# A change to a kernel

A Trainium2 kernel in raw Bass. Each change is traced through the code before it is run; then its result is given, and at the end why.

## The inputs

From the reference program:

~~~python
kernel_name = 'mk_conv_seq_d2_conv_nhwc768_r4_295d19'
~~~

The reference program's inputs, by name, type and shape:

~~~text
x: float32 [1, 48, 48, 192]
L0_conv_qkv_w: float32 [192, 576]
L0_conv_qkv_b: float32 [576]
L0_conv_proj_w: float32 [192, 192]
L0_conv_proj_b: float32 [192]
L0_conv_rel_pos_h: float32 [95, 16]
L0_conv_rel_pos_w: float32 [95, 16]
L0_conv_ln1_g: float32 [192]
L0_conv_ln1_b: float32 [192]
L0_conv_ln2_g: float32 [192]
L0_conv_ln2_b: float32 [192]
L0_conv_mlp_w1: float32 [192, 768]
L0_conv_mlp_b1: float32 [768]
L0_conv_mlp_w2: float32 [768, 192]
L0_conv_mlp_b2: float32 [192]
L1_conv_g1: float32 [192]
L1_conv_be1: float32 [192]
L1_conv_g2: float32 [192]
L1_conv_be2: float32 [192]
L1_conv_w1: float32 [8, 24, 24, 2]
L1_conv_b1: float32 [8, 24, 2]
L1_conv_w2: float32 [8, 24, 24, 2]
L1_conv_b2: float32 [8, 24, 2]
L1_conv_fc1_w: float32 [192, 768]
L1_conv_fc1_b: float32 [768]
L1_conv_fc2_w: float32 [768, 192]
L1_conv_fc2_b: float32 [192]
~~~

## The kernel

This version passes the check below. Parts that the changes do not touch are left out, as marked.

~~~python
from contextlib import ExitStack
import concourse.bass as bass
from concourse import mybir
F32 = mybir.dt.float32
F16 = mybir.dt.float16
ALU = mybir.AluOpType
ACT = mybir.ActivationFunctionType
AX = mybir.AxisListType.X
ds = bass.ds
S = 48
N = S * S
C = 192
C2 = C // 2
NH = 12
HD = C // NH
SCALE = HD ** -0.5
T = 96
NT = N // T
CT = 4
NC = NT // CT
CW = CT * T
HID = 4 * C
HM = HID // 128
KT = N // 128
QW = 2 * CW
NQ = N // QW
STEPS = NQ * KT
GS = STEPS // NQ
MP = 5
# ... lines 30 to 36 stand in the diff
BS = C // NB
R3 = S // 3
NV = 9
QR = 3 * HD + 4 * R3
# ... lines 41 to 44 left out
def rounds(eng, count, body):
    body(0)
    with eng.Fori(1, count) as c:
# ... lines 48 to 54 stand in the diff
    if not (isinstance(count, int) and count <= 0):
        eng.wait_ge(sem, count)
def norm_chunk(dve, nc, src, stats, mv, rstd, dst, sem, n, dst_free):
    dve.nop(nofuse=True)
    for t in range(CT):
        ins = nc.vector.bn_stats(stats[:, t, :], src[:, t, :])
    ins.then_inc(sem["stats"], 1)
    dve.wait_ge(sem["stats"], n + 1)
    dve.nop(nofuse=True)
    for t in range(CT):
        ins = nc.vector.bn_aggr(mv[:, t, :], stats[:, t, :])
    ins.then_inc(sem["mean"], 1)
    dve.wait_ge(sem["mean"], n + 1)
    nc.vector.tensor_scalar(rstd[:, 0, :], mv[:, :, 1], EPS, None, ALU.add).then_inc(sem["var"], 1)
    dve.wait_ge(sem["rstd"], n + 1)
    dst_free()
    for t in range(CT):
        ins = nc.vector.tensor_scalar(dst[:, t, :], src[:, t, :], mv[:, t, 0:1], rstd[:, 1, t:t + 1],
                                      ALU.subtract, ALU.mult)
    ins.then_inc(sem["out"], 1)
def norm_root(pool, nc, rstd, sem, n):
    pool.wait_ge(sem["var"], n + 1)
    nc.gpsimd.tensor_tensor(rstd[:, 1, :], rstd[:, 0, :], rstd[:, 2, :], ALU.pow).then_inc(sem["rstd"], 1)
def build(nc, d, out):
    ctx = ExitStack()
    with ctx:
        def sb(name, shape, dt=F32, where=ctx):
            return where.enter_context(nc.sbuf_tensor(name, shape, dt))
        def sem(name):
            return ctx.enter_context(nc.semaphore(name))
        def norm_sems(name):
            return {k: sem(f"{name}_{k}") for k in ("stats", "mean", "var", "rstd", "out")}
# ... lines 87 to 91 left out
        attn = sb("attn", [T, NT, C])
        v_all = sb("v_all", [128, NH, KT, HD])
        w_qkv = sb("w_qkv", [C2 + 1, 2, 3 * C])
        w_proj = sb("w_proj", [C2, 2, C])
# ... lines 96 to 98 left out
        gain = [sb(f"gain{i}", [C2, 2]) for i in range(3)]
        shift = [sb(f"shift{i}", [C2, 2]) for i in range(3)]
        rows = sb("rows", [T, 5, C])
# ... lines 102 to 107 left out
        f_w = sb("f_w", [C2, 2, 2, 2, C2])
        f_wn = sb("f_wn", [C2, 2, C2])
# ... lines 110 to 112 left out
        xh2 = [sb(f"xh{i}", [T, CT, C]) for i in range(2)]
        stats = sb("stats", [T, CT, 6])
        mv = sb("mv", [T, CT, 2])
        rstd = sb("rstd", [T, 3, CT])
# ... lines 117 to 122 left out
        with ExitStack() as r:
            khl = sb("khl", [C2, 2, 4, 2, CW], F16, r)
            rel = [sb(f"rel{i}", [S, S, S], F32, r) for i in range(2)]
            rel_hi = [sb(f"rel_hi{i}", [S, S, S], F16, r) for i in range(2)]
            xnt = [sb(f"xnt{i}", [C2 + 1, 2, CW], F32, r) for i in range(2)]
            xnk = [sb(f"xnk{i}", [C2 + 1, 2, CW], F32, r) for i in range(2)]
            xin2 = [xin, sb("xin1", [T, CT, C], F32, r)]
        with ExitStack() as r:
            stage = [sb(f"stage{i}", [128, NG, N], F16, r) for i in range(2)]
        with ExitStack() as r:
# ... lines 133 to 140 stand in the diff
        with ExitStack() as r:
            v_ext = sb("v_ext", [128, 2, KT, 32], F32, r)
            prob = sb("prob", [128, 4, QW], F32, r)
            o_sb = sb("o_sb", [128, 2, CW], F32, r)
# ... lines 145 to 151 left out
        h1 = sb("h1", [T, CT, C])
# ... lines 153 to 156 left out
        y_sb = sb("y_sb", [T, CT, C])
        f_in = sb("f_in", [2 * S, 2, KG, C])
        at_c = sb("at_c", [T, CT, C])
        at_t = sb("at_t", [C2, 2, CW])
        xb = sb("xb", [T, CT, C])
        ps = ctx.enter_context(nc.psum_tensor("ps", [128, 8, 512], F32))
# ... lines 163 to 165 left out
        fw_neg = sem("fw_neg")
# ... lines 167 to 184 left out
        q48_in = sem("q48_in")
        op_ps = sem("op_ps")
# ... lines 187 to 193 stand in the diff
        wk_ok = sem("wk_ok")
        rel_pair = sem("rel_pair")
# ... lines 196 to 198 left out
        unit_ok = sem("unit_ok")
# ... lines 200 to 204 left out
        o_ok = sem("o_ok")
        den_ok = sem("den_ok")
        at_ok = sem("at_ok")
        at_ps = sem("at_ps")
        att_ok = sem("att_ok")
        xr_in = sem("xr_in")
# ... lines 211 to 221 stand in the diff
        r3_ok = sem("r3_ok")
        fw_ps = sem("fw_ps")
        u_ok = sem("u_ok")
# ... lines 225 to 228 left out
        f1_ps = sem("f1_ps")
        fa_ok = sem("fa_ok")
        fr_ok = sem("fr_ok")
        f2_ps = sem("f2_ps")
# ... lines 233 to 235 left out
        fi_ps = sem("fi_ps")
        fu_ok = sem("fu_ok")
        fu_out = sem("fu_out")
# ... lines 239 to 244 stand in the diff
        y_out = sem("y_out")
        block = ctx.enter_context(nc.Block())
# ... lines 247 to 250 left out
        def load(eng, dst, src):
            eng.dma_start(dst, src, allow_slow_non_contiguous=True).then_inc(consts, 16)
            NCONST[0] += 16
        def load_consts(eng):
# ... lines 255 to 272 left out
            for r in range(2):
                load(eng, f_b2[r * S:(r + 1) * S, :], d["f_b2"][r:r + 1, :].to_broadcast([S, C]))
            eng.wait_ge(fw_zero, 1)
            for layer in range(2):
                for b in range(NB):
                    p0 = (b % 4) * BS
                    load(eng, f_w[p0:p0 + BS, layer, b // 4, :, p0:p0 + BS],
                         d["f_w"][layer, :, b].rearrange("r k o -> k r o"))
# ... lines 281 to 286 stand in the diff
                k = x // 6 * 5 + x % 6 + LEAD
# ... lines 288 to 294 stand in the diff
                    at[2 * q * GS + 11].append(("out", q - 1, 0))
            return at
        def is_at(n, head):
            return isinstance(n, int) and n == head
        def units_of(n):
            return units(is_at(n, 0), is_at(n, NH - 1))
        def flat(n):
            return [u for x in range(2 * STEPS) for u in units_of(n)[x]]
        before = [("max", 0, k) for k in range(GU)] + [("max", 1, k) for k in range(LEAD)]
        before.insert(GU + 5, ("mt", 0, 0))
        U_HEAD = len(flat(1))
        U_ALL = len(before) + len(flat(0)) + (NH - 2) * U_HEAD + len(flat(NH - 1)) + 1
        PAIRS = STEPS // 2
        def units_before(n):
# ... lines 309 to 320 stand in the diff
                wait_used(sp, ln1["out"], c - 1)
                sp.dma_start(xin2[c % 2][:, :, :], x_t[:, c * CT:(c + 1) * CT, :]).then_inc(x_in[c % 2], 16)
            def load_q48(c):
                sp.wait_ge(kq_out[c % 2], 64 * (c // 2 + 1))
                for r, part in enumerate((0, 1, 0)):
                    sp.dma_start(q48[r * HD:(r + 1) * HD, :, c * CW:(c + 1) * CW],
# ... lines 327 to 359 left out
            def load_k(n, p):
                for r, part in enumerate((0, 0, 1)):
                    sp.dma_start(ka[r * HD:(r + 1) * HD, p, :],
                                 kq_d[0, part:part + 1, ds(n * HD, HD), :].rearrange("o p t -> (o p) t"))\
                      .then_inc(k_in[p], 16)
# ... lines 365 to 379 left out
            def m_through_dram(n, p, q, count):
# ... lines 381 to 384 left out
                sp.dma_start(qv[QR:QR + 1, b, :, :],
                             m_d[b:b + 1, :].unsqueeze(1).to_broadcast([1, NV, QW])).then_inc(qv_in[b], 16)
            def period(n, p):
                last = is_at(n, NH - 1)
# ... lines 389 to 398 left out
                sp.wait_ge(s_ps, n * STEPS + (NQ - 1) * GS)
                load_qv(n + 1, 0, 1 - p)
                m_through_dram(n + 1, 1 - p, 0, units_to(n, "mt", NQ))
            for s in range(4):
                g, ab = s // 2, s % 2
# ... lines 404 to 418 stand in the diff
            sp.dma_start(w_dn[1][:, :, :], d["L1_conv_fc2_w"].rearrange("(k p) n -> p k n", p=128)).then_inc(w1_in, 16)
            m_through_dram(0, 0, 0, before.index(("mt", 0, 0)) + 1)
# ... lines 421 to 423 left out
            rounds(sp, NH // 2 - 1, two_periods)
            period(NH - 2, 0)
            period(NH - 1, 1)
            def load_xr(c):
                wait_used(sp, xb_ok, c)
                sp.dma_start(xin[:, :, :], x_t[:, ds(c * CT, CT), :]).then_inc(xr_in, 16)
            u1_t = u1_d.rearrange("(t a) r k c -> (a r k) t c", a=2)
            u2_t = u2_d.rearrange("(t a) r k c -> (a r k) t c", a=2)
            def store_u1(c):
                sp.wait_ge(u_ok, c + 1)
                sp.dma_start(u1_t[:, ds(c * CT, CT), :], u_sb[:, :, :]).then_inc(u_out, 16)
# ... lines 435 to 443 left out
            def f_load(g):
                for r in range(2):
                    sp.dma_start(f_in[r * S:(r + 1) * S, g % 2, :, :],
                                 u1_d[:, r, ds(g * KG, KG), :]).then_inc(f_in_ok[g % 2], 16)
            def f_store(g):
                sp.wait_ge(fu_ok, g + 1)
                for r in range(2):
                    sp.dma_start(u2_d[:, r, ds(g * KG, KG), :],
                                 f_u[r * S:(r + 1) * S, :, :]).then_inc(fu_out, 16)
# ... lines 453 to 459 left out
            sp.wait_ge(fu_out, 32 * G)
            def load_u2(c):
                wait_used(sp, iw_ps, c)
                sp.dma_start(u_sb[:, :, :], u2_t[:, ds(c * CT, CT), :]).then_inc(u2_in, 16)
# ... lines 464 to 470 stand in the diff
            sp.wait_ge(y_out, 16 * NC)
        @block.gpsimd
        def _(pool):
            nc.gpsimd.memset(rstd[:, 2, :], -0.5).then_inc(exponent, 1)
            pool.wait_ge(exponent, 1)
            for i in range(2):
                nc.gpsimd.memset(xnk[i][C2:C2 + 1, :, :], 1.0)
                ins = nc.gpsimd.memset(xnt[i][C2:C2 + 1, :, :], 1.0)
            ins.then_inc(ones_row, 1)
            pool.wait_ge(ones_row, 1)
            nc.gpsimd.memset(f_w[:, :, :, :, :], 0.0).then_inc(fw_zero, 1)
# ... lines 482 to 486 left out
            nc.gpsimd.tensor_copy(stat[1][0:S, :, 0:HD],
                                  esel[:, 0:HD].unsqueeze(1).to_broadcast([S, S, HD])).then_inc(stat_sel, 1)
# ... lines 489 to 499 left out
            pool.wait_ge(v_ok, 3 * NC)
            def copy_v(n, p):
                nc.gpsimd.tensor_copy(v_ext[:, p, :, 0:HD],
                                      v_all[:, ds(n, 1), :, :].rearrange("p o j c -> p (o j) c")).then_inc(v_in, 1)
# ... lines 504 to 510 left out
            def residual(c):
                pool.wait_ge(xr_in, 16 * (c + 1))
                wait_used(pool, x1_ok, c)
# ... lines 514 to 538 stand in the diff
            act.dma_start(rel[1][:, :, :], d["c_rel_w"]).then_inc(rel_in, 16)
            act.dma_start(esel[:, :], d["c_esel"]).then_inc(rel_in, 16)
            act.wait_ge(first_in, FIRST)
            nc.scalar.activation(w_qkv[0:C2, :, C:2 * C], w_qkv[0:C2, :, C:2 * C], ACT.Copy, scale=SCALE)
            nc.scalar.activation(w_qkv[C2:C2 + 1, 1, C:2 * C], w_qkv[C2:C2 + 1, 1, C:2 * C], ACT.Copy,
                                 scale=SCALE).then_inc(wk_ok, 1)
            def in_key_order(x):
                return x.rearrange("p (j a b) -> p a j b", j=3, b=R3)
            def gain_bias(c):
                act.wait_ge(t1_ps, c + 1)
                wait_used(act, v_ps, c - 1)
                for k in range(2):
                    nc.scalar.activation(xnt[c % 2][0:C2, k, :], ps[0:C2, k, 0:CW], ACT.Identity,
                                         bias=shift[0][:, k:k + 1], scale=gain[0][:, k:k + 1])
                    nc.scalar.activation(in_key_order(xnk[c % 2][0:C2, k, :]),
                                         ps[0:C2, k, 0:CW].rearrange("p (a j b) -> p a j b", j=3, b=R3),
                                         ACT.Identity, bias=shift[0][:, k:k + 1],
                                         scale=gain[0][:, k:k + 1]).then_inc(xnt_ok, 1)
# ... lines 557 to 560 left out
            for c in range(NC):
# ... lines 562 to 564 left out
                for i in range(4):
                    act.wait_ge(kq_ps, 4 * c + i + 1)
                    nc.scalar.activation(khl[:, c % 2, i, 0, :], ps[0:C2, 2 + i, 0:CW], ACT.Copy).then_inc(kq_hi, 1)
            def op_hi_of(i, ab, par, first):
# ... lines 569 to 571 left out
                nc.scalar.activation(tmp16[:, par, :].rearrange("p (a b) -> p a b", a=2),
                                     ps[:, 2 * par:2 * par + 2, 0:NG * S], ACT.Copy,
                                     scale=mask[:, ab:ab + 1]).then_inc(op_hi, 1)
            for par in range(4):
                op_hi_of(par, 0, par, True)
            for s in range(4):
# ... lines 578 to 583 stand in the diff
                    if not (is_at(n, 0) and s < 4):
                        act.wait_ge(pv_ps, n * PAIRS + (s - 4) // 2 + 1)
                    nc.scalar.activation(prob[:, s4(p, s), :].rearrange("p (a b) -> p a b", a=2),
                                         ps[:, 3 + 2 * (s % 2):5 + 2 * (s % 2), 0:CW],
                                         ACT.Exp).then_inc(p_ok, 1)
                    if s == 1 and not is_at(n, 0):
# ... lines 590 to 595 stand in the diff
                if q == 2:
                    act.wait_ge(unit_ps, units_to(n, "out", 0))
                elif q == 1 and not is_at(n, 0):
                    act.wait_ge(unit_ps, units_to(n, "out", -1))
# ... lines 600 to 605 stand in the diff
                period(2 * i, 0)
                period(2 * i + 1, 1)
# ... lines 608 to 629 stand in the diff
                    if m == 2:
                        between()
                    act.wait_ge(sems["up_ps"], c * HM + m + 1)
                    nc.scalar.activation(hid[:, m, :], ps[:, m % 2, 0:CW], ACT.Gelu,
                                         bias=b_up[i][:, m:m + 1]).then_inc(sems["act"], 1)
            def spectrum(c):
                act.wait_ge(fw_ps, c + 1)
                wait_used(act, u_out, 16 * c)
                nc.scalar.activation(u_sb[:, :, :].rearrange("p (a b) c -> p a (b c)", a=2),
# ... lines 639 to 670 stand in the diff
                            f_a[:, k, :, r, :],
                            ps[0:C2, 2 + k, r * KG * S:(r + 1) * KG * S].rearrange("p (k h) -> p k h", h=S),
                            ACT.Relu, bias=f_b1[:, r, k:k + 1])
                ins.then_inc(fa_ok, 1)
# ... lines 675 to 679 left out
            def block1(c, more):
                gelus(c, 1, up1, lambda: None)
                if more:
                    norm_transposed(c + 1, 1, t4_ps, xn4_ok)
# ... lines 684 to 686 left out
        def _(pe):
            def mm(o, l, r, start=True, stop=True):
                return nc.tensor.matmul(o, l, r, start=start, stop=stop)
            def transposes(src, bank):
                for k in range(2):
                    for t in range(CT):
                        ins = nc.tensor.transpose(ps[0:C2, bank + k, t * T:(t + 1) * T],
                                                  src[:, t, k * C2:(k + 1) * C2], ident[0:T, 0:T])
                return ins
# ... lines 696 to 727 left out
            def op_tile(s, i, tile, par, first):
# ... lines 729 to 731 left out
                for j in range(2):
# ... lines 733 to 738 left out
                    ins = mm(ps[:, 2 * par + j, 0:NG * S].rearrange("p (n w) -> p n w", n=NG),
                             stat[ab][0:S, ds(r, 1), :].rearrange("p o m -> p (o m)"), q)
                ins.then_inc(op_ps, 1)
            for s in range(4):
# ... lines 743 to 746 left out
                with pe.Fori(1 if s == 0 else 0, S // 8) as i:
# ... lines 748 to 754 stand in the diff
                hp, q = (p + other) % 2, group % NQ
# ... lines 756 to 762 stand in the diff
                    mm(ps[:, slot, 0:end - w], qc[0:HD + 2 * S, hp, qt * 128:(qt + 1) * 128],
                       kc[0:HD + 2 * S, hp, w:end]).then_inc(unit_ps, 1)
                elif kind == "mt":
                    pe.wait_ge(mx_red, n * NQ + group + 1)
                    nc.tensor.transpose(ps[0:GT, slot, 0:128], mx[:, q * GT:(q + 1) * GT], ident[:, :])\
                      .then_inc(unit_ps, 1)
                else:
                    pe.wait_ge(o_ok, n * NQ + group + 1)
                    for t in range(2 * CT):
                        ins = mm(ps[0:T, slot, t * (HD + 1):(t + 1) * (HD + 1)],
# ... lines 773 to 784 stand in the diff
                if j == 0 and (s >= 2 or not is_at(n, 0)):
# ... lines 786 to 789 left out
                ins = mm(ps[:, 3 + 2 * (s % 2) + j, 0:CW], ka[0:QR + 1, p, k0:k0 + 128],
                         qv[0:QR + 1, (p + q) % 2, v, j * CW:(j + 1) * CW])
                if j == 1:
                    ins.then_inc(s_ps, 1)
            def values(n, p, s):
                q = s // GS
                pe.wait_ge(p_ok, n * STEPS + s + 2)
                if s % GS == 0 and not (is_at(n, 0) and q == 0):
                    pe.wait_ge(o_ok, n * NQ + q)
                for e in range(2):
                    for j in range(2):
                        r = 32 * (2 * e + j)
                        ins = nc.tensor.matmul(ps[r:r + 32, 7, 0:CW], v_ext[:, p, (s + e) % GS, :],
                                               prob[:, s4(p, s + e), j * CW:(j + 1) * CW],
                                               start=(s % GS == 0), stop=(s % GS == GS - 2),
                                               tile_position=(0, r))
                ins.then_inc(pv_ps, 1)
            def period(n, p):
                at, u = units_of(n), 0
# ... lines 809 to 814 stand in the diff
                for s in range(0, STEPS, 2):
# ... lines 816 to 831 left out
            with pe.Fori(1, NH // 2 - 1) as i:
# ... lines 833 to 835 left out
            half[0] = None
# ... lines 837 to 859 stand in the diff
                    if m == 2:
                        between()
                    if m >= 2:
                        pe.wait_ge(sems["act"], c * HM + m - 1)
                    else:
                        wait_used(pe, sems["act"], c * HM)
                    for k in range(2):
                        ins = mm(ps[:, m % 2, 0:CW], w_up[i][:, k, m * 128:(m + 1) * 128],
                                 xnt_all[:, k, ds(c * CW, CW)], start=(k == 0), stop=(k == 1))
                    ins.then_inc(sems["up_ps"], 1)
            def down(c, i, sems):
                pe.wait_ge(sems["act"], (c + 1) * HM)
                wait_used(pe, sems["sum"], c)
                for t in range(CT):
                    for m in range(HM):
                        ins = mm(ps[0:T, 2 + t // 2, (t % 2) * C:(t % 2 + 1) * C],
                                 hid[:, m, t * T:(t + 1) * T], w_dn[i][:, m, :],
                                 start=(m == 0), stop=(m == HM - 1))
                ins.then_inc(sems["dn_ps"], 1)
            def dft(c):
                pe.wait_ge(h1_ok, c + 1)
                for j in range(2):
                    ins = mm(ps[0:4 * KF, 6 + j, 0:2 * C], dft_w[:, :],
                             h1[:, 2 * j:2 * j + 2, :].rearrange("p t c -> p (t c)"))
# ... lines 884 to 893 stand in the diff
                if not is_at(c, 0):
# ... lines 895 to 905 stand in the diff
            def transform(g):
                pe.wait_ge(f_in_ok[g % 2], 32 * (g // 2 + 1))
                wait_used(pe, fx_ok, g)
                for k in range(2):
                    for f in range(KG):
                        ins = mm(ps[0:C2, k, f * 2 * S:(f + 1) * 2 * S], f_in[:, g % 2, f, k * C2:(k + 1) * C2],
                                 dft_h[:, 0, :])
                ins.then_inc(fh_ps, 1)
            def layer1(g):
                pe.wait_ge(fx_ok, g + 1)
                wait_used(pe, fa_ok, g)
                for k in range(2):
                    for r in range(2):
# ... lines 919 to 921 left out
                        ins = mm(o, f_wn[:, k, :] if r == 0 else w_i, f_x[:, k, :, 1 - r, :], start=False)
                ins.then_inc(f1_ps, 1)
            def layer2(g):
                pe.wait_ge(fr_ok, g + 1)
                wait_used(pe, fu_ok, g)
                for f in range(KG):
                    for k in range(2):
                        o = ps[0:2 * S, 4 + f // 2, (f % 2) * C + k * C2:(f % 2) * C + (k + 1) * C2]
                        mm(o, f_a[:, k, f, :, :].rearrange("p r h -> p (r h)"), f_w[:, 1, k, 0, :], stop=False)
                        ins = mm(o, f_r[:, k, f, :, :].rearrange("p r h -> p (r h)"), f_w[:, 1, k, 1, :],
# ... lines 932 to 959 left out
            def block1(c, more):
                up(c, 1, up1, xn4_ok, lambda: inverse_w(c + 1) if more else None)
                down(c, 1, up1)
                if more:
                    norm_transposed(c + 1, ln4, t4_ps)
# ... lines 965 to 970 left out
        def _(dve):
# ... lines 972 to 1006 left out
            for p in range(2):
                dve.wait_ge(kq_out[p], 64 * NC // 2)
            dve.wait_ge(stat_done, 4)
            for s in range(4):
                if s >= 2:
                    dve.wait_ge(q_out[s % 2], 16)
                base = s * S // 2
# ... lines 1014 to 1019 stand in the diff
                dve.wait_ge(unit_ps, count + 1)
                if kind == "max":
                    if k == 0:
                        wait_used(dve, mx_red, 0 if is_at(n, 0) and group < NQ else n * NQ + group - 2)
                    nc.vector.tensor_reduce(mx_p[:, q * GT + k // MP, k % MP:k % MP + 1], ps[:, slot, 0:min(MW, N - k % MP * MW)], AX,
                                            ALU.max).then_inc(unit_ok, 1)
                    if k == GU - 1:
                        dve.wait_ge(unit_ok, count + 1)
                        nc.vector.tensor_reduce(mx[:, q * GT:(q + 1) * GT], mx_p[:, q * GT:(q + 1) * GT, :], AX,
                                                ALU.max).then_inc(mx_red, 1)
                elif kind == "mt":
                    if not (is_at(n, 0) and group == 0):
                        dve.wait_ge(m_out, 16 * (n * NQ + group))
                    nc.vector.tensor_scalar(mneg[:, :], ps[0:GT, slot, 0:128], -1.0, None,
                                            ALU.mult).then_inc(unit_ok, 1)
                else:
                    o = ps[0:T, slot, 0:2 * CT * (HD + 1)].rearrange("p (t c) -> p t c", c=HD + 1)
                    head = n - 1 if group < 0 else n
                    dve.wait_ge(unit_ok, count)
                    nc.vector.reciprocal(rden[:, :], o[:, :, HD]).then_inc(den_ok, 1)
                    dve.wait_ge(den_ok, n * NQ + group + 1)
                    nc.vector.tensor_tensor(attn[:, 2 * CT * q:2 * CT * (q + 1), ds(head * HD, HD)],
                                            o[:, :, 0:HD], rden[:, :].unsqueeze(2).to_broadcast([T, 2 * CT, HD]),
# ... lines 1043 to 1048 stand in the diff
            period(0, 0)
            period(1, 1)
            with dve.Fori(1, NH // 2 - 1) as i:
                period(2 * i, 0)
# ... lines 1053 to 1093 stand in the diff
                nc.vector.tensor_tensor(f_y[:, 0:4, :].rearrange("p (a b) c -> p a b c", a=2),
                                        ps[0:2 * S, 4:6, 0:2 * C].rearrange("p a (b c) -> p a b c", b=2),
                                        f_b2[:, :].unsqueeze(1).unsqueeze(1).to_broadcast([2 * S, 2, 2, C]), ALU.add)
                nc.vector.tensor_tensor(f_y[:, 4, :], ps[0:2 * S, 6, 0:C], f_b2[:, :], ALU.add).then_inc(fy_ok, 1)
# ... lines 1098 to 1104 stand in the diff
                dve.wait_ge(iw_ps, c + 1)
                x3_c = x1[:, ds(c * CT, CT), :]
                nc.vector.tensor_tensor(x3_c.rearrange("p (a b) c -> p a (b c)", a=2), ps[0:T, 6:8, 0:2 * C],
                                        r3[:, ds(c * CT, CT), :].rearrange("p (a b) c -> p a (b c)", a=2),
                                        ALU.add).then_inc(x3_ok, 1)
                dve.wait_ge(x3_ok, c + 1)
                norm_chunk(dve, nc, x3_c, stats, mv, rstd, xh2[0], ln4, c,
                           lambda: wait_used(dve, t4_ps, c))
# ... lines 1113 to 1119 stand in the diff
_FLAT = ("L0_conv_qkv_w", "L0_conv_proj_w", "L0_conv_proj_b", "L0_conv_ln1_g", "L0_conv_ln1_b", "L0_conv_ln2_g",
         "L0_conv_ln2_b", "L0_conv_mlp_w1", "L0_conv_mlp_b1", "L0_conv_mlp_w2", "L0_conv_mlp_b2", "L1_conv_g1",
         "L1_conv_be1", "L1_conv_g2", "L1_conv_be2", "L1_conv_fc1_w", "L1_conv_fc1_b", "L1_conv_fc2_w",
         "L1_conv_fc2_b")
def constants():
# ... lines 1125 to 1138 left out
    row, col = rh % R3 == x, rw % R3 == x
# ... lines 1140 to 1191 left out
~~~

## The check

Each version is built for the chip and then run in the instruction-level simulator with its race detector on. The run must end, and the outputs must be finite and agree with the reference within bounds. A version can fail by a data race, a semaphore race, a deadlock, NaN or inf, wrong values, a read of memory that it has not written, or a refusal by the build. The simulator fills memory that was never written with NaN and refuses most reads of bytes that still belong to an earlier tile. The race detector takes semaphore waits and drains, with what follows from them, as order. Queue order serves between TensorE's matmuls and transposes, except in the row-tile case below; on another engine it does not order a compute instruction's write after an earlier compute instruction's read, whatever the distance. It also counts as data races, when nothing orders them, two engines on one PSUM bank and 32-partition quadrant, reads included; two matmuls from different row tiles of one tiling mode into one bank and quadrant; and two Pool instructions in which different Q7 cores both read or both write the same 16 partitions, the cores being counted from each operand's start partition. A wait on an engine's compute instruction covers its earlier compute instructions. Most reads of SBUF or PSUM bytes last written under another tensor's name are refused, padding included.

## Change 1, to the kernel above

~~~diff
--- before.py
+++ after.py
@@ -30,7 +30,7 @@
 MW = 464
 GT = KT // NQ
 GU = GT * MP
-LEAD = 20
+LEAD = 15
 NG = 6
 KF = S // 2 + 1
 NB = 8
@@ -48,7 +48,8 @@
         body(c)
 def chunks(eng, body):
     body(0, True)
-    with eng.Fori(1, NC - 1) as c:
+    body(1, True)
+    with eng.Fori(2, NC - 1) as c:
         body(c, True)
     body(NC - 1, False)
 def wait_used(eng, sem, count):
@@ -133,8 +134,9 @@
             x1 = sb("x1", [T, NT, C], F32, r)
             xnt_all = sb("xnt_all", [C2, 2, N], F32, r)
             r3 = sb("r3", [T, NT, C], F32, r)
-        qc, ka, kc = (sb(n, [128, 2, N], F16) for n in ("qc", "ka", "kc"))
+        qc, kc = (sb(n, [128, 2, N], F16) for n in ("qc", "kc"))
         qv = sb("qv", [128, 2, NV, QW], F16)
+        ka = sb("ka", [128, 2, N], F16)
         with ExitStack() as r:
             q48 = sb("q48", [128, NH, N], F16, r)
             stat = [sb(f"stat{i}", [128, S, 128], F16, r) for i in range(2)]
@@ -187,7 +189,7 @@
         op_hi = sem("op_hi")
         op_out = sem("op_out")
         q_out = [sem("q_out0"), sem("q_out1")]
-        onehot_in = sem("onehot_in")
+        onehot_in = [sem("onehot_in_k"), sem("onehot_in_c")]
         c_in = [sem("c_in0"), sem("c_in1")]
         k_in = [sem("k_in0"), sem("k_in1")]
         qv_in = [sem("qv_in0"), sem("qv_in1")]
@@ -211,11 +213,12 @@
         xb_ok = sem("xb_ok")
         pr_ps = sem("pr_ps")
         x1_ok = sem("x1_ok")
+        x1b_ok = sem("x1b_ok")
         ln2 = norm_sems("ln2")
         t2_ps = sem("t2_ps")
         xn2_ok = sem("xn2_ok")
-        up0 = {k: sem(f"mlp0_{k}") for k in ("up_ps", "act", "dn_ps", "sum", "out")}
-        up1 = {k: sem(f"mlp1_{k}") for k in ("up_ps", "act", "dn_ps", "sum", "out")}
+        up0 = {k: sem(f"mlp0_{k}") for k in ("up_ps", "act", "dn_ps", "sum")}
+        up1 = {k: sem(f"mlp1_{k}") for k in ("up_ps", "act", "dn_ps", "sum")}
         ln3 = norm_sems("ln3")
         h1_mul = sem("h1_mul")
         h1_ok = sem("h1_ok")
@@ -239,6 +242,7 @@
         u2_in = sem("u2_in")
         iw_ps = sem("iw_ps")
         x3_ok = sem("x3_ok")
+        x3b_ok = sem("x3b_ok")
         ln4 = norm_sems("ln4")
         t4_ps = sem("t4_ps")
         xn4_ok = sem("xn4_ok")
@@ -281,6 +285,7 @@
         def wait_consts(eng):
             eng.wait_ge(consts, ALL_CONSTS)
         ALL_CONSTS = 16 * (2 + 1 + 4 + 2 + 5 + 4 + 1 + 2 + 2 * NB)
+        GROUP_K = LEAD % 5 + 5
         def units(first, last):
             at = {x: [] for x in range(2 * STEPS)}
             for x in range(2 * STEPS):
@@ -288,7 +293,7 @@
                 if x % 6 < 5:
                     if not (last and k // GU >= NQ - 1):
                         at[x].append(("max", k // GU + 1, k % GU))
-                elif k % GU == 5 and not (last and k // GU >= NQ):
+                elif k % GU == GROUP_K and not (last and k // GU >= NQ):
                     at[x].append(("mt", k // GU, 0))
             for q in range(NQ):
                 if not (first and q == 0):
@@ -309,12 +314,16 @@
             return len(before) + (0 if is_at(n, 0) else n * U_HEAD - 1)
         def units_to(n, kind, group):
             return units_before(n) + [u[:2] for u in flat(n)].index((kind, group)) + 1
+        FREE_BANK = 2
         def ring_slot(n, p, u):
+            if is_at(n, NH - 1) and flat(n)[u][:2] == ("out", 1):
+                return FREE_BANK
             return (len(before) + (0 if is_at(n, 0) else p * U_HEAD - 1) + u) % RING
         def s4(p, s):
             return (p * STEPS + s) % 4
         RING = 3
         assert U_HEAD % RING == 0 and MW * (MP - 1) < N <= MW * MP <= 512 * MP
+        AT_SLOT, PROJECT_SLOT, NORM_SLOT = 64, 72, 92
         @block.sync
         def _(sp):
             def load_x(c):
@@ -404,15 +413,16 @@
                 if s == 3:
                     sp.wait_ge(q_out[0], 32)
                     for p in range(2):
-                        sp.dma_start(ka[3 * HD:QR + 1, p, :], d["c_onehot"]).then_inc(onehot_in, 16)
-                        sp.dma_start(kc[HD:HD + 2 * S, p, :], d["c_onehot_c"]).then_inc(onehot_in, 16)
+                        sp.dma_start(kc[HD:HD + 2 * S, p, :], d["c_onehot_c"]).then_inc(onehot_in[1], 16)
                     sp.wait_ge(q_out[1], 16)
                     load_c(0, 0)
-                    load_k(0, 0)
                 sp.wait_ge(op_out, (s + 1) * S // 2)
                 sp.dma_start(q_d[ab, g * NG:(g + 1) * NG].rearrange("n p t -> p n t"),
                              stage[s % 2][:, :, :]).then_inc(q_out[s % 2], 16)
             sp.wait_ge(q_out[1], 32)
+            for p in range(2):
+                sp.dma_start(ka[3 * HD:QR + 1, p, :], d["c_onehot"]).then_inc(onehot_in[0], 16)
+            load_k(0, 0)
             load_qv(0, 0, 0)
             load_c(1, 1)
             sp.dma_start(w_up[1][:, :, :], d["L1_conv_fc1_w"].rearrange("(k p) n -> p k n", p=C2)).then_inc(w1_in, 16)
@@ -464,7 +474,7 @@
             def block1(c, more):
                 if more:
                     load_u2(c + 1)
-                sp.wait_ge(up1["out"], c + 1)
+                sp.wait_ge(up1["sum"], c + 1)
                 sp.dma_start(out_t[:, ds(c * CT, CT), :], y_sb[:, :, :]).then_inc(y_out, 16)
             load_u2(0)
             chunks(sp, block1)
@@ -514,25 +524,25 @@
                 nc.gpsimd.tensor_tensor(xb[:, :, :], xin[:, :, :],
                                         rows[:, 0:1, :].to_broadcast([T, CT, C]), ALU.add).then_inc(xb_ok, 1)
                 norm_root(pool, nc, rstd, ln2, c)
+                bias_into(c, 1, ln2, x1b_ok)
+            def bias_into(c, row, norm, done):
+                pool.wait_ge(norm["out"], c + 1)
+                x1_c = x1[:, ds(c * CT, CT), :]
+                nc.gpsimd.tensor_tensor(x1_c, x1_c, rows[:, row:row + 1, :].to_broadcast([T, CT, C]),
+                                        ALU.add).then_inc(done, 1)
             def block0(c, more):
                 if more:
                     residual(c + 1)
                 norm_root(pool, nc, rstd, ln3, c)
-                pool.wait_ge(ln3["out"], c + 1)
-                wait_used(pool, fw_ps, c)
-                nc.gpsimd.tensor_tensor(h1[:, :, :], xh2[1][:, :, :],
-                                        rows[:, 2:3, :].to_broadcast([T, CT, C]), ALU.mult).then_inc(h1_mul, 1)
-                pool.wait_ge(h1_mul, c + 1)
-                nc.gpsimd.tensor_tensor(h1[:, :, :], h1[:, :, :],
-                                        rows[:, 3:4, :].to_broadcast([T, CT, C]), ALU.add).then_inc(h1_ok, 1)
                 pool.wait_ge(h1_ok, c + 1)
                 nc.gpsimd.tensor_tensor(r3[:, ds(c * CT, CT), :], h1[:, :, :], y_sb[:, :, :],
                                         ALU.add).then_inc(r3_ok, 1)
             residual(0)
             chunks(pool, block0)
-            def round_9(c):
+            def block1(c):
                 norm_root(pool, nc, rstd, ln4, c)
-            rounds(pool, NC, round_9)
+                bias_into(c, 4, ln4, x3b_ok)
+            rounds(pool, NC, block1)
         @block.scalar
         def _(act):
             act.dma_start(rel[0][:, :, :], d["c_rel_h"]).then_inc(rel_in, 16)
@@ -578,6 +588,19 @@
                 with act.Fori(s * S // 8 + (s == 0), (s + 1) * S // 8) as i:
                     for par in range(4):
                         op_hi_of(4 * i + par, s % 2, par, False)
+            def attn_chunk(c):
+                wait_used(act, at_ps, c)
+                nc.scalar.activation(at_c[:, :, :], attn[:, ds(c * CT, CT), :], ACT.Copy).then_inc(at_ok, 1)
+            def attn_transposed(c, bank=4):
+                act.wait_ge(at_ps, c + 1)
+                wait_used(act, pr_ps, c)
+                nc.scalar.activation(at_t[:, :, :], ps[0:C2, bank:bank + 2, 0:CW], ACT.Copy).then_inc(att_ok, 1)
+            def norm_transposed(c, i, ps_sem, done, bank=4):
+                act.wait_ge(ps_sem, c + 1)
+                for k in range(2):
+                    nc.scalar.activation(xnt_all[:, k, ds(c * CW, CW)], ps[0:C2, bank + k, 0:CW], ACT.Identity,
+                                         bias=shift[1 + i][:, k:k + 1], scale=gain[1 + i][:, k:k + 1])\
+                      .then_inc(done, 1)
             def period(n, p):
                 for s in range(STEPS):
                     act.wait_ge(s_ps, n * STEPS + s + 1)
@@ -590,6 +613,14 @@
                         out_group(n - 1, 1 - p, NQ - 1)
                     elif s % GS == 1 and s > 1:
                         out_group(n, p, s // GS - 1)
+                    if is_at(n, NH - 1):
+                        if s == AT_SLOT // 2 - 3:
+                            act.wait_ge(unit_ok, units_to(n, "out", 0))
+                            attn_chunk(0)
+                        if s == AT_SLOT // 2 + 1:
+                            attn_transposed(0, 0)
+                        if s == NORM_SLOT // 2 + 1:
+                            norm_transposed(0, 0, t2_ps, xn2_ok, 0)
             def out_group(n, p, q):
                 par = (NQ * p + q) % 2
                 act.wait_ge(pv_ps, n * PAIRS + (q + 1) * (GS // 2))
@@ -600,6 +631,8 @@
                 elif q == 0 and not is_at(n, 0):
                     act.wait_ge(unit_ps, units_to(n - 1, "out", 1))
                 nc.scalar.activation(o_sb[:, par, :], ps[:, 7, 0:CW], ACT.Copy).then_inc(o_ok, 1)
+            wait_consts(act)
+            nc.scalar.activation(f_wn[:, :, :], f_w[:, 0, :, 1, :], ACT.Copy, scale=-1.0).then_inc(fw_neg, 1)
             period(0, 0)
             period(1, 1)
             with act.Fori(1, NH // 2 - 1) as i:
@@ -608,22 +641,6 @@
             period(NH - 2, 0)
             period(NH - 1, 1)
             out_group(NH - 1, 1, NQ - 1)
-            wait_consts(act)
-            nc.scalar.activation(f_wn[:, :, :], f_w[:, 0, :, 1, :], ACT.Copy, scale=-1.0).then_inc(fw_neg, 1)
-            act.wait_ge(unit_ok, U_ALL)
-            def attn_chunk(c):
-                wait_used(act, at_ps, c)
-                nc.scalar.activation(at_c[:, :, :], attn[:, ds(c * CT, CT), :], ACT.Copy).then_inc(at_ok, 1)
-            def attn_transposed(c):
-                act.wait_ge(at_ps, c + 1)
-                wait_used(act, pr_ps, c)
-                nc.scalar.activation(at_t[:, :, :], ps[0:C2, 4:6, 0:CW], ACT.Copy).then_inc(att_ok, 1)
-            def norm_transposed(c, i, ps_sem, done):
-                act.wait_ge(ps_sem, c + 1)
-                for k in range(2):
-                    nc.scalar.activation(xnt_all[:, k, ds(c * CW, CW)], ps[0:C2, 4 + k, 0:CW], ACT.Identity,
-                                         bias=shift[1 + i][:, k:k + 1], scale=gain[1 + i][:, k:k + 1])\
-                      .then_inc(done, 1)
             def gelus(c, i, sems, between):
                 wait_used(act, sems["dn_ps"], c)
                 for m in range(HM):
@@ -639,32 +656,31 @@
                                      ps[0:4 * KF, 6:8, 0:2 * C], ACT.Copy).then_inc(u_ok, 1)
             def block0(c, more):
                 if more:
+                    if is_at(c, 1):
+                        act.wait_ge(unit_ok, U_ALL)
                     attn_chunk(c + 1)
                 gelus(c, 0, up0, lambda: attn_transposed(c + 1) if more else None)
                 if more:
                     norm_transposed(c + 1, 0, t2_ps, xn2_ok)
                 if not is_at(c, 0):
                     spectrum(c - 1)
-            attn_chunk(0)
-            attn_transposed(0)
-            norm_transposed(0, 0, t2_ps, xn2_ok)
             chunks(act, block0)
             spectrum(NC - 1)
             def f_transformed(g):
                 act.wait_ge(fh_ps, g + 1)
-                act.wait_ge(f1_ps, g)
+                wait_used(act, f1_ps, g)
                 nc.scalar.activation(f_x[:, :, :, :, :].rearrange("p a k r h -> p a (k r h)"),
                                      ps[0:C2, 0:2, 0:KG * 2 * S], ACT.Copy).then_inc(fx_ok, 1)
             def f_inverse(g):
                 act.wait_ge(fi_ps, g + 1)
-                act.wait_ge(fu_out, 32 * g)
+                wait_used(act, fu_out, 32 * g)
                 nc.scalar.activation(f_u[:, 0:4, :].rearrange("p (a b) c -> p a (b c)", a=2),
                                      ps[0:2 * S, 4:6, 0:2 * C], ACT.Copy)
                 nc.scalar.activation(f_u[:, 4, :], ps[0:2 * S, 6, 0:C], ACT.Copy).then_inc(fu_ok, 1)
             f_transformed(0)
             for g in range(G):
                 act.wait_ge(f1_ps, g + 1)
-                act.wait_ge(f2_ps, g)
+                wait_used(act, f2_ps, g)
                 for k in range(2):
                     for r in range(2):
                         ins = nc.scalar.activation(
@@ -748,7 +764,7 @@
                     for par in range(4):
                         op_tile(s, 4 * i + par, 4 * i + par + base, par, False)
             pe.wait_ge(op_out, 2 * S)
-            pe.wait_ge(onehot_in, 64)
+            pe.wait_ge(onehot_in[1], 32)
             def ring_unit(n, p, unit, count, slot):
                 kind, group, k = unit
                 other = group // NQ % 2 if group > 0 else 0
@@ -756,7 +772,8 @@
                 if kind == "max" and q == 0 and k == 0:
                     pe.wait_ge(c_in[hp], 128 * (heads_like(n, p) + 1 + (p if other else 0)))
                 if not (isinstance(count, int) and count < RING):
-                    pe.wait_ge(unit_ok, count - RING + 1)
+                    ends = is_at(n, NH - 1) and kind == "out" and group > 0
+                    pe.wait_ge(unit_ok, count - (0 if ends else RING - 1))
                 if kind == "max":
                     qt, w = q * GT + k // MP, k % MP * MW
                     end = min(w + MW, N)
@@ -773,12 +790,27 @@
                                  o_sb[:, (NQ * p + group) % 2, (t % CT) * T:(t % CT + 1) * T],
                                  sel[:, t // CT, :])
                     ins.then_inc(unit_ps, 1)
+            def attn_transposed(c, bank=4):
+                pe.wait_ge(at_ok, c + 1)
+                wait_used(pe, xn2_ok, 2 * c)
+                transposes(at_c, bank).then_inc(at_ps, 1)
+            def project(c, bank=6):
+                pe.wait_ge(att_ok, c + 1)
+                for t in range(CT):
+                    for k in range(2):
+                        ins = mm(ps[0:T, bank + t // 2, (t % 2) * C:(t % 2 + 1) * C],
+                                 at_t[:, k, t * T:(t + 1) * T], w_proj[:, k, :], start=(k == 0), stop=(k == 1))
+                ins.then_inc(pr_ps, 1)
+            def norm_transposed(c, norm, done, bank=4):
+                pe.wait_ge(norm["out"], c + 1)
+                transposes(xh2[0], bank).then_inc(done, 1)
             def heads_like(n, p):
                 return half[0] if half[0] is not None else n // 2
             half = [None]
             for u, unit in enumerate(before):
                 ring_unit(0, 0, unit, u, u % RING)
             pe.wait_ge(v_one, 1)
+            pe.wait_ge(onehot_in[0], 32)
             wait_consts(pe)
             def scores(n, p, s, j):
                 k0, q = (s % GS) * 128, s // GS
@@ -809,6 +841,15 @@
                 pe.wait_ge(k_in[p], 48 * (heads_like(n, p) + 1))
                 def slot_units(x):
                     nonlocal u
+                    if is_at(n, NH - 1):
+                        if x == AT_SLOT:
+                            pe.wait_ge(unit_ok, units_before(n) + u)
+                            attn_transposed(0, 0)
+                        if x == PROJECT_SLOT:
+                            project(0, 0)
+                        if x == NORM_SLOT:
+                            pe.wait_ge(x1_ok, 1)
+                            norm_transposed(0, ln2, t2_ps, 0)
                     for unit in at[x]:
                         ring_unit(n, p, unit, units_before(n) + u, ring_slot(n, p, u))
                         u += 1
@@ -837,23 +878,6 @@
             period(NH - 2, 0)
             period(NH - 1, 1)
             values(NH - 1, 1, STEPS - 2)
-            ring_unit(NH - 1, 1, ("out", NQ - 1, 0), U_ALL - 1, (U_ALL - 1) % RING)
-            pe.wait_ge(unit_ok, U_ALL)
-            pe.wait_ge(o_ok, NH * NQ)
-            def attn_transposed(c):
-                pe.wait_ge(at_ok, c + 1)
-                wait_used(pe, xn2_ok, 2 * c)
-                transposes(at_c, 4).then_inc(at_ps, 1)
-            def project(c):
-                pe.wait_ge(att_ok, c + 1)
-                for t in range(CT):
-                    for k in range(2):
-                        ins = mm(ps[0:T, 6 + t // 2, (t % 2) * C:(t % 2 + 1) * C],
-                                 at_t[:, k, t * T:(t + 1) * T], w_proj[:, k, :], start=(k == 0), stop=(k == 1))
-                ins.then_inc(pr_ps, 1)
-            def norm_transposed(c, norm, done):
-                pe.wait_ge(norm["out"], c + 1)
-                transposes(xh2[0], 4).then_inc(done, 1)
             def up(c, i, sems, xn_ok, between):
                 pe.wait_ge(xn_ok, 2 * c + 2)
                 for m in range(HM):
@@ -884,10 +908,13 @@
                 ins.then_inc(fw_ps, 1)
             def block0(c, more):
                 up(c, 0, up0, xn2_ok, lambda: attn_transposed(c + 1) if more else None)
+                if is_at(c, 0):
+                    ring_unit(NH - 1, 1, ("out", NQ - 1, 0), U_ALL - 1, FREE_BANK)
                 if more:
-                    if not is_at(c, 0):
-                        wait_used(pe, u_ok, 0 if is_at(c, 1) else c - 1)
+                    wait_used(pe, u_ok, c - 1)
                     project(c + 1)
+                if is_at(c, 0):
+                    pe.wait_ge(unit_ok, U_ALL)
                 down(c, 0, up0)
                 if more:
                     norm_transposed(c + 1, ln2, t2_ps)
@@ -895,11 +922,8 @@
                     if more:
                         pe.wait_ge(x1_ok, c + 2)
                     else:
-                        pe.wait_ge(u_ok, c - 1)
+                        wait_used(pe, u_ok, c - 1)
                     dft(c - 1)
-            attn_transposed(0)
-            project(0)
-            norm_transposed(0, ln2, t2_ps)
             chunks(pe, block0)
             pe.wait_ge(u_ok, NC - 1)
             dft(NC - 1)
@@ -1014,6 +1038,16 @@
                 with dve.Fori(0, S // 8) as i:
                     for par in range(4):
                         operand(s, 4 * i + par, 4 * i + par + base, par)
+            def projected(c, bank=6):
+                dve.wait_ge(pr_ps, c + 1)
+                dve.wait_ge(xb_ok, c + 1)
+                x1_c = x1[:, ds(c * CT, CT), :]
+                nc.vector.tensor_tensor(x1_c.rearrange("p (a b) c -> p a (b c)", a=2), ps[0:T, bank:bank + 2, 0:2 * C],
+                                        xb[:, :, :].rearrange("p (a b) c -> p a (b c)", a=2),
+                                        ALU.add).then_inc(x1_ok, 1)
+                dve.wait_ge(x1_ok, c + 1)
+                norm_chunk(dve, nc, x1_c, stats, mv, rstd, xh2[0], ln2, c,
+                           lambda: wait_used(dve, t2_ps, c))
             def ring_unit(n, p, unit, count, slot):
                 kind, group, k = unit
                 q = group % NQ
@@ -1043,6 +1077,8 @@
                                             ALU.mult).then_inc(unit_ok, 1)
             def period(n, p):
                 for u, unit in enumerate(flat(n)):
+                    if is_at(n, NH - 1) and unit[:2] == ("out", 1):
+                        projected(0, 0)
                     ring_unit(n, p, unit, units_before(n) + u, ring_slot(n, p, u))
             for u, unit in enumerate(before):
                 ring_unit(0, 0, unit, u, u % RING)
@@ -1053,41 +1089,34 @@
                 period(2 * i + 1, 1)
             period(NH - 2, 0)
             period(NH - 1, 1)
-            ring_unit(NH - 1, 1, ("out", NQ - 1, 0), U_ALL - 1, (U_ALL - 1) % RING)
+            ring_unit(NH - 1, 1, ("out", NQ - 1, 0), U_ALL - 1, FREE_BANK)
             wait_consts(dve)
-            def projected(c):
-                dve.wait_ge(pr_ps, c + 1)
-                dve.wait_ge(xb_ok, c + 1)
-                x1_c = x1[:, ds(c * CT, CT), :]
-                nc.vector.tensor_tensor(x1_c.rearrange("p (a b) c -> p a (b c)", a=2), ps[0:T, 6:8, 0:2 * C],
-                                        xb[:, :, :].rearrange("p (a b) c -> p a (b c)", a=2),
-                                        ALU.add).then_inc(x1_ok, 1)
-                dve.wait_ge(x1_ok, c + 1)
-                norm_chunk(dve, nc, x1_c, stats, mv, rstd, xh2[0], ln2, c,
-                           lambda: wait_used(dve, t2_ps, c))
-            def mlp_sum(c, i, sems, res, free):
+            def mlp_sum(c, sems, res_ok, free):
                 dve.wait_ge(sems["dn_ps"], c + 1)
+                dve.wait_ge(res_ok, c + 1)
                 free()
-                two = dict(a=2)
-                nc.vector.tensor_tensor(y_sb[:, :, :].rearrange("p (a b) c -> p a (b c)", **two),
-                                        ps[0:T, 2:4, 0:2 * C], res.rearrange("p (a b) c -> p a (b c)", **two),
+                nc.vector.tensor_tensor(y_sb[:, :, :].rearrange("p (a b) c -> p a (b c)", a=2),
+                                        ps[0:T, 2:4, 0:2 * C],
+                                        x1[:, ds(c * CT, CT), :].rearrange("p (a b) c -> p a (b c)", a=2),
                                         ALU.add).then_inc(sems["sum"], 1)
-                dve.wait_ge(sems["sum"], c + 1)
-                nc.vector.tensor_tensor(y_sb[:, :, :], y_sb[:, :, :],
-                                        rows[:, 1 + 3 * i:2 + 3 * i, :].to_broadcast([T, CT, C]),
-                                        ALU.add).then_inc(sems["out"], 1)
-                dve.wait_ge(sems["out"], c + 1)
             def block0(c, more):
                 if more:
                     projected(c + 1)
-                mlp_sum(c, 0, up0, x1[:, ds(c * CT, CT), :], lambda: wait_used(dve, r3_ok, c))
-                norm_chunk(dve, nc, y_sb, stats, mv, rstd, xh2[1], ln3, c,
-                           lambda: wait_used(dve, h1_mul, c))
-            projected(0)
+                mlp_sum(c, up0, x1b_ok, lambda: wait_used(dve, r3_ok, c))
+                dve.wait_ge(up0["sum"], c + 1)
+                norm_chunk(dve, nc, y_sb, stats, mv, rstd, xh2[1], ln3, c, lambda: None)
+                dve.wait_ge(ln3["out"], c + 1)
+                wait_used(dve, fw_ps, c)
+                wait_used(dve, r3_ok, c)
+                nc.vector.tensor_tensor(h1[:, :, :], xh2[1][:, :, :],
+                                        rows[:, 2:3, :].to_broadcast([T, CT, C]), ALU.mult).then_inc(h1_mul, 1)
+                dve.wait_ge(h1_mul, c + 1)
+                nc.vector.tensor_tensor(h1[:, :, :], h1[:, :, :],
+                                        rows[:, 3:4, :].to_broadcast([T, CT, C]), ALU.add).then_inc(h1_ok, 1)
             chunks(dve, block0)
             for g in range(G):
                 dve.wait_ge(fa_ok, g + 1)
-                dve.wait_ge(f2_ps, g)
+                wait_used(dve, f2_ps, g)
                 nc.vector.tensor_scalar(f_r[:, :, :, 0, :], f_a[:, :, :, 1, :], -1.0, None, ALU.mult)
                 nc.vector.tensor_copy(f_r[:, :, :, 1, :], f_a[:, :, :, 0, :]).then_inc(fr_ok, 1)
                 dve.wait_ge(f2_ps, g + 1)
@@ -1098,7 +1127,7 @@
                 dve.wait_ge(fy_ok, g + 1)
                 nc.vector.tensor_scalar(f_c[:, :, :], f_y[:, :, :], -LAM, LAM, ALU.max, ALU.min).then_inc(fc_ok, 1)
                 dve.wait_ge(fc_ok, g + 1)
-                dve.wait_ge(fi_ps, g)
+                wait_used(dve, fi_ps, g)
                 nc.vector.tensor_tensor(f_o[:, :, :], f_y[:, :, :], f_c[:, :, :], ALU.subtract).then_inc(fo_ok, 1)
             dve.wait_ge(r3_ok, NC)
             def inverse(c):
@@ -1113,7 +1142,7 @@
             def block1(c, more):
                 if more:
                     inverse(c + 1)
-                mlp_sum(c, 1, up1, x1[:, ds(c * CT, CT), :], lambda: wait_used(dve, y_out, 16 * c))
+                mlp_sum(c, up1, x3b_ok, lambda: wait_used(dve, y_out, 16 * c))
             inverse(0)
             chunks(dve, block1)
         assert NCONST[0] == ALL_CONSTS, (NCONST[0], ALL_CONSTS)
~~~

### Trace

1. Hunks in order.
 - LEAD goes from 20 to 15. `chunks` peels chunk 1. The allocation order becomes qc, kc, qv, ka.
 - `onehot_in` splits in two. New x1b_ok and x3b_ok; the mlp "out" semaphores go.
 - GROUP_K, FREE_BANK = 2 and the slots 64, 72, 92 are added.
 - SP loads the ka rows later and stores on up1["sum"]. Pool gains `bias_into` on x1, and the h1 work moves to DVE.
 - ACT and PE do chunk 0's transpose, projection and norm inside head 11, in banks 0 and 1. f_wn is made earlier.
 - DVE does `projected(0, 0)` before ("out", 1). The last out unit moves into PE's `block0(0)`. Several `wait_ge(.., g)` become `wait_used`.

2. Constants: N=2304, KT=18, NQ=3, GS=18, STEPS=54, GT=6, GU=30, NC=6. With LEAD 15, GROUP_K = 5. In k = x//6*5 + x%6 + 15, maxes run k=15..104, and mt falls at k=35, 65, 95, which is x=23, 59, 95. The last max of group 1 (k=29) is at x=16, before x=23. Outs are at x=11, 47, 83. U_HEAD = 90+3+3 = 96, divisible by 3. Scores of group 1 start at x=36 and of group 2 at x=72, both after their mt. The schedule holds.

3. Head 11: maxes k=15..59 end at x=52, mt 2 is at x=59, and mt 3 is excluded by `last and k // GU >= NQ`. Only ("out", 1) at x=83 remains, so flat(11) has 45+2+3 = 50 units. Does x=64 find banks 0 and 1 idle? `pe.wait_ge(unit_ok, units_before(n) + u)` with u=49 covers every unit evacuated by DVE. Out 1 then takes bank 2 with unit_ok >= count. Idle, so no bank is shared.

4. Bytes under the overlay, if the stacked scopes reuse the base. qc 9216, kc 9216, qv 27648, ka 9216 total 55296; x1, xnt_all and r3 are 18432 each, also 55296. x1 covers qc and kc; xnt_all covers 18432..36864, inside qv; r3 covers the qv tail and ka. DVE writes x1 chunk 0 after pr_ps, and PE's last qc/kc read is x=52, before x=72. That order holds.

5. Does xnt_all chunk 0 hit live qv at ACT s=47? It writes 18432..19968 and 27648..29184. qv buffer 0 is 18432..32256 and buffer 1 is 32256..46080. Head 11 has p=1, so group 2 reads `(p + q) % 2` = 1 and group 1 read buffer 0, ending at step 35. ACT is behind t2_ps from x=92, after those reads. The writes miss the live buffer.

6. Stage buffers are 27648 bytes each. kc lies in stage0, and its one-hot load follows `q_out[0]` >= 32. ka at 46080 lies in stage1, used at s=3, and its loads now follow `q_out[1]` >= 32. PE waits `onehot_in[1]` 32 before the first maxes and `onehot_in[0]` 32 before scores; each total needs both DMAs in full. The Trainium skill warns only about partial counts over DMAs in flight, and 32 is the full sum.

7. Deadlock inside head 11?
 - ACT s=29 waits for out 0 (x=47, whose o_sb came at s=19), then gives at_ok. PE x=64 waits at_ok, and ACT at s=29 needs only s_ps up to step 29 and pv_ps up to pair 13 (steps 24 and 25).
 - ACT s=33 waits at_ps from x=64. PE x=72 waits att_ok, which needs steps up to 33.
 - DVE then takes pr_ps and xb_ok. Pool needs xr_in, which SP issues after its own last period. That placement and Pool's lines before `residual` are left out; the printed SP waits concern s_ps and, up to head 10, mt 3, both earlier.
 - PE x=92 waits x1_ok and ln2["out"], given by DVE and Pool, neither needing later PE work in printed lines. ACT s=47 waits t2_ps. Values of 46 need the exp of 47, issued before that wait. No cycle appears.

8. Banks 0 and 1 in sequence: the transpose is read by ACT before att_ok; projection writes follow and DVE reads before x1_ok; PE x=92 waits x1_ok; up(0) waits xn2_ok 2. Banks 4 and 5 in `attn_transposed(1)` follow at_ok 2, after ACT's last exp and out copy. Project(1) in 6 and 7 follows att_ok 2, after ACT's bank 7 read. Each hand-over has its wait.

9. The last out is issued after up(0), in bank 2, with unit_ok >= U_ALL-1. Down(0) writes banks 2 and 3 after `pe.wait_ge(unit_ok, U_ALL)`. DVE reads it before projected(1), which PE feeds afterwards. Attn chunk 1 is tiles 4..7, covered by out 0; chunk 2 waits `U_ALL` at c=1. Could hid, written by gelus(0), share bytes with o_sb, still to be read by this out? The hid allocation is left out, so this cannot be judged.

10. `bias_into`: Pool writes x1_c after norm["out"] c+1, so DVE's reads of it are over. DVE's `mlp_sum` waits x1b_ok or x3b_ok c+1. Rows 1 and 4 match the old 1+3*i. The old y contained the bias too, so ln3's input and r3 keep their values up to rounding. Operands are SBUF, legal for Pool, starting at partition 0.

11. Removed waits: sems["out"] went. mv is rewritten by `bn_aggr` of ln3 after projected(c+1) read it; DVE queue order would not serve there, but `dve.wait_ge(up0["sum"], c + 1)` covers the earlier DVE instructions. After ln3, `ln3["out"]` is waited. xh2[1] is rewritten after h1_mul c. In block1, x3_ok precedes the next norm.

12. h1 on DVE: the write at c waits fw_ps c (dft c-1) and r3_ok c (Pool's read). PE reaches dft(c-1) after x1_ok c+2, which DVE gives in projected(c+1), earlier in the same block. At c=0 no wait is needed; at c=5 fw_ps 5 comes from dft(4), guarded by u_ok 4. y_sb's rewrite waits r3_ok c, and DVE's own read ended at ln3["out"]. Orders hold at first, middle and last.

13. project(c+1) waits u_ok c-1: for c=1 that is zero, right since no dft has run; for c=2 it is 1, spectrum(0). SP stores on up1["sum"], now the final y_sb write, and the next write waits y_out. The `wait_used` forms in the f stage only drop waits for zero.

14. f_wn before the periods: ACT now waits consts, as PE already does before scores; gain and shift are thus loaded for s=47. PE's w_proj was read after `wait_consts(pe)` and still is.

15. Weighing: no printed line yields a fault. The riskiest new access is xnt_all chunk 0 over qv during the last group, closed by `qv[0:QR + 1, (p + q) % 2, ...]` together with the t2_ps wait. The remaining doubt is hid against o_sb and the unseen Pool and SP lines. The forecast is a pass.

Verdict before the run: it passes the check (chance of passing: 77 in 100).

### Result

The version passed the check.

## Why change 1 passed

A near version failed with a data race:

~~~text
RaceCondition: Single-core race (core 0)
WRITE(ka) without proper synchronization with prior op WRITE(stage1) which is DVE instruction #195, but this WRITE is only synchronized with DVE instructions through #194. The current op is SDMA packets on HWDGE queue of SP (qSPDynamicHW) engines 0,1,2,3,4,5,6,7,8,9,10,11,12 (#94 on engine 0).
Prior Instruction I-8850 : DVE TensorTensor out=[dt.float16@stage1_set:R[DVE_tmp_8855][[13824, 128], [1, 2], [48, 288]]] in=[dt.float32@ps_set:[[4096, 128], [512, 2], [1, 288]], dt.float16@tmp16_set:[[2304, 128], [1, 576]]] op=AluOpType.subtract  update:S[op_out]++1
[cut]
~~~

From that version to this one (the hunks that bear on the fault; 2 others are left out):

~~~diff
--- before.py
+++ after.py
@@ -190,5 +190,5 @@
         op_out = sem("op_out")
         q_out = [sem("q_out0"), sem("q_out1")]
-        onehot_in = sem("onehot_in")
+        onehot_in = [sem("onehot_in_k"), sem("onehot_in_c")]
         c_in = [sem("c_in0"), sem("c_in1")]
         k_in = [sem("k_in0"), sem("k_in1")]
@@ -414,13 +414,14 @@
                     sp.wait_ge(q_out[0], 32)
                     for p in range(2):
-                        sp.dma_start(ka[3 * HD:QR + 1, p, :], d["c_onehot"]).then_inc(onehot_in, 16)
-                        sp.dma_start(kc[HD:HD + 2 * S, p, :], d["c_onehot_c"]).then_inc(onehot_in, 16)
+                        sp.dma_start(kc[HD:HD + 2 * S, p, :], d["c_onehot_c"]).then_inc(onehot_in[1], 16)
                     sp.wait_ge(q_out[1], 16)
                     load_c(0, 0)
-                    load_k(0, 0)
                 sp.wait_ge(op_out, (s + 1) * S // 2)
                 sp.dma_start(q_d[ab, g * NG:(g + 1) * NG].rearrange("n p t -> p n t"),
                              stage[s % 2][:, :, :]).then_inc(q_out[s % 2], 16)
             sp.wait_ge(q_out[1], 32)
+            for p in range(2):
+                sp.dma_start(ka[3 * HD:QR + 1, p, :], d["c_onehot"]).then_inc(onehot_in[0], 16)
+            load_k(0, 0)
             load_qv(0, 0, 0)
             load_c(1, 1)
@@ -764,5 +765,5 @@
                         op_tile(s, 4 * i + par, 4 * i + par + base, par, False)
             pe.wait_ge(op_out, 2 * S)
-            pe.wait_ge(onehot_in, 64)
+            pe.wait_ge(onehot_in[1], 32)
             def ring_unit(n, p, unit, count, slot):
                 kind, group, k = unit
@@ -810,4 +811,5 @@
                 ring_unit(0, 0, unit, u, u % RING)
             pe.wait_ge(v_one, 1)
+            pe.wait_ge(onehot_in[0], 32)
             wait_consts(pe)
             def scores(n, p, s, j):
~~~

The place most easily broken is the byte reuse between `ka` and `stage1`. The change allocates `ka` last. The printed shapes, laid out over the reused base, put `stage1` at bytes 27648 to 55296 and `ka` at 46080 to 55296. In the old order `ka` sat at 9216 to 18432, inside `stage0`, where `sp.wait_ge(q_out[0], 32)` sufficed.

The near version kept that wait for the new place. It comes after the s = 2 store, which had waited for `op_out` 72, so it says nothing about DVE's s = 3 writes into `stage1`. The message reports this: WRITE(ka) is ordered only through DVE #194, while #195 is a subtract into `stage1` that increments `op_out`. The copy runs on engines 0 to 12. The one-hot rows 48 to 112 number 65, whose largest divisor up to 16 is 13, so the DMA is a `c_onehot` load.

The passing version issues the two `c_onehot` loads into `ka` and `load_k(0, 0)` after the loop, behind `sp.wait_ge(q_out[1], 32)`. The second `stage1` store waits for all 96 `op_out` increments, and its full count shows that its reads are over. PE then waits for `onehot_in[0]` at 32 before scores. The deciding rule, from message and code, is that a DMA into reused bytes needs a wait covering the compute engines' last accesses under the old name.

The trace in hindsight. The forecast was right. Step 6 decided it: it put `ka` at 46080 inside `stage1` and closed it with `q_out[1]` at 32. Step 15 ranked `xnt_all` over `qv` as the riskiest access, while the near run broke at `ka`. Step 4 assumed that the scopes reuse the base; the message's overlap of `ka` with `stage1` agrees. Step 9 left `hid` against `o_sb` open, and step 7 left the unprinted Pool and SP lines open; the pass shows no race or deadlock there in the simulator. A chip run is not run.

To carry over. When buffers in reused memory are allocated in a new order, recompute which old buffer each now covers, and check that every early load into it waits for that buffer's last writes and reads.
